# A change to a kernel

A Trainium2 kernel in raw Bass. Each change is traced through the code before it is run; then its result is given, and at the end why.

## The inputs

From the reference program:

~~~python
kernel_name = 'mk_vit_tower_postln_d1_tok_img1024_r4_6b3ebd'
~~~

The reference program's inputs, by name, type and shape:

~~~text
x: float32 [16, 3, 96, 96]
L0_tok_W_lin: float32 [256, 768]
L0_tok_b_lin: float32 [256]
L0_tok_class_token: float32 [1, 1, 256]
L0_tok_position_embeddings: float32 [1, 37, 256]
L0_attn_Wq: float32 [256, 1024]
L0_attn_Wk: float32 [256, 1024]
L0_attn_Wv: float32 [256, 512]
L0_attn_Wa: float32 [256, 8]
L0_attn_Wb: float32 [256, 8]
L0_attn_Wg: float32 [256, 512]
L0_attn_Wo: float32 [512, 256]
L0_attn_A_log: float32 [8]
L0_attn_dt_bias: float32 [8]
L0_attn_conv_q: float32 [1024, 4]
L0_attn_conv_k: float32 [1024, 4]
L0_attn_conv_v: float32 [512, 4]
L0_attn_o_norm_w: float32 [64]
L0_ffn_weight_q: int8 [256, 256]
L0_ffn_weight_scale: float32 [256]
L0_ffn_bias: float32 [256]
~~~

## The kernel

This version passes the check below. Parts that the changes do not touch are left out, as marked.

~~~python
from contextlib import ExitStack
import numpy as np
import concourse.bass as bass
from concourse import mybir
F32 = mybir.dt.float32
BF16 = mybir.dt.bfloat16
I8 = mybir.dt.int8
I32 = mybir.dt.int32
ALU = mybir.AluOpType
ACT = mybir.ActivationFunctionType
AX = mybir.AxisListType
P = 128
NSEQ, T = 16, 37
NCP = NSEQ // 2
SEAT = 64
NTOK = NSEQ * T
HSEQ = NSEQ // 2
HTOK = HSEQ * T
D = 256
DC = D // P
NF = 6
NPATCH = T - 1
HPATCH = HSEQ * NPATCH
H, KD, VD = 8, 128, 64
NPAIR = H // 2
NCH = 2 * H
KS = 4
ROWS = SEAT + T
XW = 2 * T
DROWS = 48
BETA_ROW = 32
EPS_NORM2 = 1e-12
EPS_RMS = 1e-5
EPS_LN = 1e-5
EPS_Q = 1e-6
EULER = float(np.e)
MAGIC = 12582912.0
WARM = 8
CUTS = (0, 8, 18, 28, T)
FIRST_STEP = T - 1
OUT_ROWS = ((28, T), (18, 28), (8, 18), (4, 8), (0, 4))
NDRAM = 3
NOUT = len(OUT_ROWS)
PIECES = ((0, 512), (512, NTOK))
FIRST_PIECES = ((0, HTOK), (HTOK, 512), (512, NTOK))
N_FIRST = 13 + NOUT
N_ZEROED = N_FIRST + 3
NT = 5
TAIL = NTOK - (NT - 1) * P
GROUPS = ((0, 1), (2, 3), (4,))
NG = len(GROUPS)
LN_STEPS = tuple(2 * len(g) + 1 for g in GROUPS)
Q_STEPS = tuple(len(g) + 2 for g in GROUPS)
def rows_of(n):
    return P if n < NT - 1 else TAIL
def group_of(n):
    return n // 2
def vit_layer(nc, xT, wlin, wq, wk, wv, wg, wab, wo, pos, vecs, taps, adt, onw, idn, wffn, fvec, out):
    with ExitStack() as ctx:
        def sb(name, shape, dt=F32):
            return ctx.enter_context(nc.sbuf_tensor(name, shape, dt))
        def bank2(name):
            return ctx.enter_context(nc.psum_tensor(name, [P, 2, 512], F32))
        def sem(name):
            return ctx.enter_context(nc.semaphore(name))
        def scratch(name, shape):
            return nc.dram_tensor(name, shape, F32, kind="Internal").ap()
        z_rows = scratch("z_rows", (BETA_ROW + H, NTOK))
        e_rows = scratch("e_rows", (H, 2, NCP, DROWS, XW))
        w_rows = [scratch(f"w_rows{j}", (2, hi - lo, SEAT, T)) for j, (lo, hi) in enumerate(OUT_ROWS[:NDRAM])]
        x_sb = sb("x_sb", [P, 2, NF, HPATCH])
        wlin_sb = sb("wlin_sb", [P, NF, D])
        ident = sb("ident", [P, P])
        pos_sb = sb("pos_sb", [P, DC, T])
        vec_sb = sb("vec_sb", [P, 2, DC])
        tap_sb = sb("tap_sb", [P, NPAIR * 5 * KS])
        wab_sb = sb("wab_sb", [P, DC, BETA_ROW + H])
        adt_sb = sb("adt_sb", [P, 2])
        onw_sb = sb("onw_sb", [P, 1])
        wkq_sb = sb("wkq_sb", [P, 2, NPAIR, DC, 2 * KD])
        wv_sb = sb("wv_sb", [P, NPAIR, DC, 2 * VD])
        wg_sb = sb("wg_sb", [P, NPAIR, DC, 2 * VD])
        wo_sb = sb("wo_sb", [P, NPAIR, D])
        wf8 = sb("wf8", [P, DC * D // 4], I32)
        wf = sb("wf", [P, DC, D], BF16)
        fv_sb = sb("fv_sb", [P, 2, D])
        idb16 = sb("idb16", [P, P], BF16)
        hT = sb("hT", [P, DC, NTOK])
        clsp = sb("clsp", [P, DC])
        posb = sb("posb", [P, DC, NPATCH])
        conv = [sb(f"conv{j}", [P, NTOK]) for j in range(3)]
        KQ = sb("KQ", [P, H, NSEQ, 2, T])
        squares = sb("squares", [P, H, NTOK])
        qsq = [squares[:, j, :] for j in range(H)]
        e_sb = [sb(f"e_sb{j}", [P, NCP * XW]) for j in range(3)]
        z_sb = sb("z_sb", [BETA_ROW + H, NTOK])
        za, zb, zabs, ztanh, btanh, zpos, alpha_pos, alpha_neg, alpha_row, beta = [
            sb(n, [P, T]) for n in ("za", "zb", "zabs", "ztanh", "btanh", "zpos", "alpha_pos", "alpha_neg", "alpha_row", "beta")]
        expA = sb("expA", [P, 1])
        euler = sb("euler", [P, 1])
        silu_warm = sb("silu_warm", [P, 1])
        diag = sb("diag", [P, T * T])
        dec = sb("dec", [P, T * T])
        X = sb("X", [P, T, 2, T])
        n2c, rk2, cs, nk, rn = [sb(n, [P, T]) for n in ("n2c", "rk2", "cs", "nk", "rn")]
        tmp = sb("tmp", [P, 19 * 18])
        Ls = sb("Ls", [P, T, T])
        half_c = sb("half_c", [P, 1])
        Wout = [sb(f"Wout{j}", [P, hi - lo, T]) for j, (lo, hi) in enumerate(OUT_ROWS)]
        Wt = sb("Wt", [ROWS, NCP, H, T])
        xv = [sb(f"xv{j}", [P, NTOK]) for j in range(2)]
        vdiag = sb("vdiag", [P, NPAIR * KS, P])
        vT = [sb(f"vT{j}", [P, NSEQ * SEAT]) for j in range(2)]
        Vt = wkq_sb[:, :, :, :, :].rearrange("p a b c d -> p (a b c d)").rearrange("p (q n c) -> p q n c", q=NPAIR, c=P)
        ones = sb("ones", [P, VD])
        blk = sb("blk", [P, P])
        nqe = x_sb[:, :, :, :].rearrange("p a f n -> p (a f n)")[:, 0:NPAIR * NTOK].rearrange("p (q t) -> p q t", t=NTOK)
        gateT = sb("gateT", [P, NPAIR, NTOK])
        norm_tiles = squares[:, NPAIR:2 * NPAIR, :].rearrange("p q (x t) -> p (q x) t", x=2)
        osq = [norm_tiles[:, j, :] for j in range(2)]
        rs_o = [norm_tiles[:, 2 + j, :] for j in range(6)]
        OT = squares[:, 0:NPAIR, :]
        mq_bias = sb("mq_bias", [P, 1])
        q_bias = sb("q_bias", [P, 1])
        mhalf_c = sb("mhalf_c", [P, 4])
        kq_flat = KQ[:, :, :, :, :].rearrange("p h n x t -> p (h n x t)")
        def tiles_in(j):
            return kq_flat[:, j * NT * D:(j + 1) * NT * D].rearrange("p (n d) -> p n d", d=D)
        h1, h1b, hr, f2, x2, res = [tiles_in(j) for j in range(6)]
        alpha = wlin_sb[:, :, :].rearrange("p j d -> p (j d)")[:, 0:T * T].rearrange("p (s t) -> p s t", t=T)
        wlin_flat = wlin_sb[:, :, :].rearrange("p j d -> p (j d)").bitcast(BF16)
        hq = wlin_flat[:, 0:NT * D].rearrange("p (n d) -> p n d", d=D)
        hqT = wlin_flat[:, NT * D:2 * NT * D].rearrange("p (n c t) -> p n c t", c=DC, t=P)
        st1 = sb("st1", [P, NT, 6])
        mv1 = sb("mv1", [P, NT, 2])
        rs1 = sb("rs1", [P, NT])
        amax = sb("amax", [P, NT])
        qs = sb("qs", [P, NT])
        rqs = sb("rqs", [P, NT])
        st2 = sb("st2", [P, NT, 6])
        mv2 = sb("mv2", [P, NT, 2])
        ve = sb("ve", [P, 2, NT])
        rs2 = sb("rs2", [P, NT])
        nm1 = sb("nm1", [P, NT])
        nmr = sb("nmr", [P, NT])
        warm = sb("warm", [P, 512], BF16)
        PB = [bank2(f"PB{j}") for j in range(3)]
        SC = bank2("SC")
        def flat(j):
            return PB[j][:, :, :].rearrange("p a b -> p (a b)")[:, 0:NTOK]
        BANK = [PB[j][:, x, :] for j in range(3) for x in range(2)] + [SC[:, 0, :]]
        PX = [BANK[n // 2][0:rows_of(n), n % 2 * D:n % 2 * D + D] for n in range(NT)]
        PF = PX
        PO = BANK[3:7]
        PSS = SC[:, 1, 0:HTOK]
        PQT = [PO[group_of(n)].bitcast(BF16)[:, (n % 2) * DC * P:(n % 2 + 1) * DC * P].rearrange("p (c t) -> p c t", c=DC)[:, :, 0:rows_of(n)]
               for n in range(NT)]
        small_loaded = sem("small_loaded")
        patch_loaded = [sem(f"patch_loaded{j}") for j in range(NF)]
        late_patch_loaded = [sem(f"late_patch_loaded{j}") for j in range(NF)]
        wk_loaded = [sem(f"wk_loaded{p}") for p in range(NPAIR)]
        wq_loaded = [sem(f"wq_loaded{p}") for p in range(NPAIR)]
        ident_loaded = sem("ident_loaded")
        wv_loaded = sem("wv_loaded")
        wg_loaded = sem("wg_loaded")
        tail_loaded = sem("tail_loaded")
        zeroed = sem("zeroed")
        warm_zeroed = sem("warm_zeroed")
        patch_done = sem("patch_done")
        h_step = sem("h_step")
        z_done = sem("z_done")
# ... lines 172 to 202 left out
        unit_taken = sem("unit_taken")
# ... lines 204 to 213 left out
        ss_done = sem("ss_done")
        ssn_made = sem("ssn_made")
        rsl_made = sem("rsl_made")
        rs_made = sem("rs_made")
        og_made = sem("og_made")
        ot_made = sem("ot_made")
        wo_ready = sem("wo_ready")
        ffn_weights_made = sem("ffn_weights_made")
# ... lines 222 to 242 left out
        def by_parity(x):
            return x.rearrange("p (n s t) -> p s n t", s=2, t=T)
        W_READS = 16 * 2 * NDRAM
        W_DIRECT = 16 * 2 * sum(hi - lo for lo, hi in OUT_ROWS[NDRAM:])
        block = ctx.enter_context(nc.Block())
        def steps_before(s):
            return 2 * (FIRST_STEP - s)
        def e_store(q, h, par):
            return q.dma_start(e_rows[h, par].rearrange("n s c -> s n c"),
                               e_sb[h % 3][par * SEAT:par * SEAT + DROWS, :].rearrange("s (n c) -> s n c", c=XW))
        def x_read(q, h):
            return q.dma_start(X[h:P:H, :, :, :].rearrange("p s x t -> p (s x t)"),
                               e_rows[h].rearrange("x n s c -> (x n) (s c)")[:, 0:T * XW])
        def w_store(q, j, par):
            return q.dma_start(w_rows[j][par].rearrange("s p t -> p s t"), Wout[j][par * SEAT:(par + 1) * SEAT, :, :])
        def w_read(q, j, par):
            lo, hi = OUT_ROWS[j]
            return q.dma_start(Wt[par * SEAT + lo:par * SEAT + hi, :, :, :].rearrange("s n h t -> s (n h t)"),
                               w_rows[j][par].rearrange("s p t -> s (p t)"))
        def w_row(q, j, par, s):
            to = par * SEAT + s
            return q.dma_start(Wt[to:to + 1, :, :, :].rearrange("s n h t -> s (n h t)"),
                               Wout[j][par * SEAT:(par + 1) * SEAT, s - OUT_ROWS[j][0], :])
# ... lines 266 to 302 left out
            def rows_back(j):
                sp.wait_ge(w_stored[j], 32)
                for par in range(2):
                    w_read(sp, j, par).then_inc(w_early, 16)
            def rows_direct(j):
                sp.wait_ge(wout_made[j], 1)
                for s in range(*OUT_ROWS[j]):
                    w_row(sp, j, 0, s).then_inc(w_last, 16)
# ... lines 311 to 327 left out
        def _(gp):
            gp.memset(diag[:, :], 0.0).then_inc(zeroed, 1)
            for j in range(2):
                gp.memset(vT[j][:, :].rearrange("p (n s) -> p n s", s=SEAT)[:, :, T:], 0.0).then_inc(zeroed, 1)
            gp.memset(ones[:, :], 1.0).then_inc(zeroed, 1)
            gp.memset(blk[:, :], 0.0).then_inc(zeroed, 1)
            for j in range(NOUT):
                gp.memset(Wout[j][:, :, :], 0.0).then_inc(zeroed, 1)
            gp.memset(mq_bias[:, :], -EPS_NORM2 * EPS_RMS).then_inc(zeroed, 1)
            gp.memset(q_bias[:, :], EPS_NORM2 * EPS_RMS).then_inc(zeroed, 1)
            gp.memset(mhalf_c[:, :], -0.5).then_inc(zeroed, 1)
            gp.memset(half_c[:, :], 0.5).then_inc(zeroed, 1)
# ... lines 340 to 348 left out
            def tap_diagonals():
                gp.wait_ge(ident_loaded, 16)
                gp.wait_ge(small_loaded, 16 * 5)
                for p in range(NPAIR):
                    for d in range(KS):
                        i = (p * 5 + 4) * KS + KS - 1 - d
                        gp.tensor_scalar(vdiag[:, p * KS + d, :], ident[:, :], tap_sb[:, i:i + 1], None, ALU.mult).then_inc(vdiag_made, 1)
            def square_q(h):
                gp.wait_ge(silu_done, 2 * h + 2)
                q = KQ[:, h, :, 1, :]
                gp.tensor_tensor(qsq[h].rearrange("p (n t) -> p n t", t=T), q, q, ALU.mult).then_inc(qsq_made, 1)
            def out_weights():
                gp.wait_ge(tail_loaded, 16 * 4)
                gp.tensor_scalar(wo_sb[:, :, :], wo_sb[:, :, :], onw_sb[:, 0:1], None, ALU.mult).then_inc(wo_ready, 1)
            def ffn_weights():
                gp.tensor_copy(wf[:, :, :].rearrange("p c n -> p (c n)"), wf8[:, :].bitcast(I8)).then_inc(ffn_weights_made, 1)
                gp.wait_ge(ident_loaded, 16)
                gp.tensor_copy(idb16[:, :], ident[:, :]).then_inc(ffn_weights_made, 1)
            def decays():
                gp.wait_ge(small_loaded, 16 * 5)
                gp.tensor_tensor(expA[:, :], euler[:, :], adt_sb[:, 0:1], ALU.pow).then_inc(adt_exp, 1)
                gp.wait_ge(alpha_act, 2)
                gp.tensor_scalar(ztanh[:, :], ztanh[:, :], 0.5, 0.5, ALU.mult, ALU.add).then_inc(alpha_pool, 1)
                gp.wait_ge(alpha_pool, 1)
                gp.wait_ge(adt_exp, 1)
                gp.tensor_tensor(alpha_neg[:, :], ztanh[:, :], expA[:, :].broadcast_to([P, T]), ALU.pow).then_inc(alpha_pool, 1)
                gp.wait_ge(zpos_made, 1)
                gp.tensor_tensor(alpha_pos[:, :], euler[:, :].broadcast_to([P, T]), zpos[:, :], ALU.pow).then_inc(alpha_pool, 1)
                gp.wait_ge(alpha_pool, 3)
                gp.tensor_tensor(alpha_row[:, :], alpha_neg[:, :], alpha_pos[:, :], ALU.mult).then_inc(alpha_pool, 1)
            def row_norm():
                gp.wait_ge(solve_pre, 3)
                gp.tensor_tensor(nk[:, :], n2c[:, :], half_c[:, :].broadcast_to([P, T]), ALU.pow).then_inc(nk_made, 1)
                gp.wait_ge(nk_made, 1)
                gp.tensor_tensor(rn[:, :], cs[:, :], nk[:, :], ALU.mult).then_inc(rn_made, 1)
            def row_out(j):
                lo, hi = OUT_ROWS[j]
                t0 = max(c for c in CUTS if c <= lo)
                gp.wait_ge(rn_made, 1)
                gp.wait_ge(zeroed, N_ZEROED)
                gp.wait_ge(solve_step, steps_before(lo))
                gp.tensor_tensor(Wout[j][:, :, t0:], X[:, lo:hi, 1, t0:], rn[:, lo:hi].unsqueeze(2).broadcast_to([P, hi - lo, T - t0]),
                                 ALU.mult).then_inc(wout_made[j], 1)
            gp.wait_ge(zeroed, N_ZEROED)
            gp.wait_ge(patch_done, 2 * DC)
# ... lines 394 to 403 left out
            def deviation(g, norm):
                step, rs, made = ((ln1_step, rs1, rs1_made), (ln2_step, rs2, rs2_made))[norm]
                t = slice(GROUPS[g][0], GROUPS[g][-1] + 1)
                gp.wait_ge(step[g], LN_STEPS[g])
                gp.tensor_tensor(rs[:, t], ve[:, norm, t], mhalf_c[:, 0:len(GROUPS[g])], ALU.pow).then_inc(made, 1)
            def with_bias(n):
                gp.wait_ge(h1_made, n + 1)
                r = rows_of(n)
                gp.tensor_tensor(h1b[0:r, n, :], h1[0:r, n, :], fv_sb[0:r, 1, :], ALU.add).then_inc(h1b_made, 1)
            def residual(n):
                gp.wait_ge(scaled_made, n + 1)
                gp.wait_ge(h1b_made, n + 1)
                gp.tensor_tensor(x2[:, n, :], f2[:, n, :], h1b[:, n, :], ALU.add).then_inc(x2_made[0], 1)
            deviation(0, 0)
            with_bias(0)
# ... lines 419 to 430 left out
        def _(act):
# ... lines 432 to 436 left out
            def bank_of(c):
                return flat((c + 2) % 3)
            def tap0(c):
                act.wait_ge(proj_done, c + 1)
                if c > 2:
                    act.wait_ge(silu_done, c - 2)
                i = ((c // 4) * 5 + c % 4) * KS + KS - 1
                act.activation(conv[c % 3][:, :], bank_of(c), ACT.Copy,
                               scale=tap_sb[:, i:i + 1]).then_inc(conv0_made, 1)
            def silu(c):
                act.wait_ge(tapped, 3 * c + 3)
                act.activation(KQ[:, c // 2, :, c % 2, :], conv[c % 3][:, :].rearrange("p (n t) -> p n t", t=T), ACT.Silu).then_inc(silu_done, 1)
            def copy_e(h):
                act.wait_ge(scores_done, h + 1)
                if h > 2:
                    act.wait_ge(e_stored[(h - 3) % 2], 32 * ((h - 3) // 2 + 1))
                act.activation(e_sb[h % 3][:, :].rearrange("p (b c) -> p b c", b=2), SC[:, :, 0:NCP * XW // 2], ACT.Copy).then_inc(e_copied, 1)
            def unit_bank(u):
                return flat(u % 3)
            def copy_xv(p):
                act.wait_ge(unit_done, p + 1)
                if p > 1:
                    act.wait_ge(vconv_done, p - 1)
                act.activation(xv[p % 2][:, :], unit_bank(p), ACT.Copy).then_inc(xv_copied, 1)
            def silu_v(p):
                act.wait_ge(vconv_done, p + 1)
                if p > 1:
                    act.wait_ge(vtrans_done, p - 1)
                act.activation(vT[p % 2][:, :].rearrange("p (b n s) -> p b n s", b=2, s=SEAT)[:, :, :, 0:T],
                               PB[p % 3][:, :, 0:HTOK].rearrange("p b (n t) -> p b n t", t=T), ACT.Silu).then_inc(v_silu, 1)
            def scaled_l(first, last):
                for s in range(first, last - 1, -1):
                    if s == FIRST_STEP:
                        act.wait_ge(solve_pre, 3)
                    if s + 1 in CUTS[1:]:
                        act.wait_ge(decayed, len(CUTS) - CUTS.index(s + 1))
                    act.activation(Ls[:, s, 0:s], X[:, 0:s, 0, s], ACT.Copy, scale=cs[:, s:s + 1]).then_inc(l_scaled, 1)
            def copy_vt(p):
                act.wait_ge(vtrans_done, p + 1)
                act.activation(Vt[0:ROWS, p, :, :].rearrange("p (b n) c -> p b (n c)", b=2), SC[0:ROWS, :, :], ACT.Copy).then_inc(v_copied, 1)
            def gate(p, u):
                act.wait_ge(unit_done, u + 1)
                act.activation(gateT[:, p, :], unit_bank(u), ACT.Silu).then_inc(unit_taken, 1)
            def q_floor(p, u):
                act.wait_ge(unit_done, u + 1)
                act.activation(nqe[:, p, :], unit_bank(u), ACT.Relu, bias=mq_bias[:, 0:1],
                               scale=EPS_RMS).then_inc(unit_taken, 1)
            act.wait_ge(small_loaded, 16 * 5)
            act.activation(silu_warm[:, :], adt_sb[:, 0:1], ACT.Silu)
            tap0(0)
            act.wait_ge(z_done, 1)
            act.activation(z_sb[:, :].rearrange("p (a n) -> p a n", a=2), SC[0:BETA_ROW + H, :, 0:HTOK], ACT.Copy).then_inc(z_copied, 1)
            tap0(1)
            silu(0)
# ... lines 491 to 495 left out
            act.wait_ge(z_loaded, 16 * 4)
            act.activation(zabs[:, :], za[:, :], ACT.Abs, bias=adt_sb[:, 1:2]).then_inc(zabs_made, 1)
            act.activation(btanh[:, :], zb[:, :], ACT.Tanh, scale=0.5).then_inc(alpha_act, 1)
            act.wait_ge(zabs_made, 1)
            act.activation(ztanh[:, :], zabs[:, :], ACT.Tanh, scale=0.5).then_inc(alpha_act, 1)
            silu(3)
            copy_e(0)
# ... lines 503 to 515 left out
            silu(9)
            copy_e(3)
            tap0(11)
            silu(10)
            tap0(12)
            silu(11)
            copy_e(4)
            tap0(13)
            silu(12)
            copy_e(5)
            tap0(14)
            silu(13)
            tap0(15)
            act.wait_ge(alpha_pool, 4)
            act.wait_ge(alpha_zeroed, 1)
            act.activation(alpha[:, :, 1:], alpha_row[:, 1:].unsqueeze(1).broadcast_to([P, T, T - 1]), ACT.Copy).then_inc(alpha_spread, 1)
            silu(14)
            copy_e(6)
            silu(15)
            copy_xv(0)
            copy_e(7)
            act.wait_ge(e_copied, H)
            e_store(act, H - 1, 1).then_inc(late_e_stored, 16)
            copy_xv(1)
            silu_v(0)
            copy_xv(2)
            scaled_l(FIRST_STEP, 29)
            silu_v(1)
            copy_vt(0)
            copy_xv(3)
            scaled_l(28, 20)
            silu_v(2)
            copy_vt(1)
            silu_v(3)
            copy_vt(2)
            scaled_l(19, 1)
            copy_vt(3)
            for p in range(NPAIR):
                gate(p, 4 + p)
            for p in range(NPAIR):
                q_floor(p, 8 + p)
            def square_o(i):
                act.wait_ge(o_done, i + 1)
                if i > 1:
                    act.wait_ge(ss_done, i - 1)
                for s in range(2):
                    act.activation(by_parity(osq[i % 2])[:, s], PO[(2 * i + s) % 4][:, 0:HTOK // 2].rearrange("p (n t) -> p n t", t=T),
                                   ACT.Square).then_inc(osq_made, 1)
            def log_ss(i):
                act.wait_ge(ssn_made, i + 1)
                act.activation(rs_o[i % 6], rs_o[i % 6], ACT.Ln, bias=q_bias[:, 0:1]).then_inc(rsl_made, 1)
            def inverse_root(i):
                act.wait_ge(rsl_made, i + 1)
                act.activation(rs_o[i % 6], rs_o[i % 6], ACT.Exp, scale=-0.5).then_inc(rs_made, 1)
            def norm1(n):
                act.wait_ge(nm1_made, group_of(n) + 1)
                r = rows_of(n)
                act.activation(h1[0:r, n, :], PX[n], ACT.Identity, bias=nm1[0:r, n:n + 1],
                               scale=rs1[0:r, n:n + 1]).then_inc(h1_made, 1)
            def rounded(n):
                g, r = group_of(n), rows_of(n)
                act.wait_ge(q_step[g], Q_STEPS[g])
                act.activation(hr[0:r, n, :], h1[0:r, n, :], ACT.Copy, bias=MAGIC, scale=rqs[0:r, n:n + 1]).then_inc(hr_made, 1)
            def integers(n):
                r = rows_of(n)
                act.wait_ge(hr_made, n + 1)
                act.activation(hq[0:r, n, :], hr[0:r, n, :], ACT.Copy, bias=-MAGIC).then_inc(hq_made, 1)
            def norm2(n):
                act.wait_ge(nmr_made, 1)
                act.activation(res[:, n, :], x2[:, n, :], ACT.Identity, bias=nmr[:, n:n + 1],
                               scale=rs2[:, n:n + 1]).then_inc(res_made, 1)
            for j in range(NDRAM, NOUT):
                act.wait_ge(wout_made[j], 1)
                for s in range(*OUT_ROWS[j]):
                    w_row(act, j, 1, s).then_inc(w_last, 16)
            act.activation(silu_warm[:, :], expA[:, :], ACT.Ln)
            square_o(0)
            square_o(1)
            log_ss(0)
            square_o(2)
            log_ss(1)
            square_o(3)
            log_ss(2)
            square_o(4)
            log_ss(3)
            square_o(5)
            log_ss(4)
            square_o(6)
            inverse_root(0)
            square_o(7)
            for i in range(1, 5):
                inverse_root(i)
            for i in range(5, 8):
                log_ss(i)
            for i in range(5, 8):
                inverse_root(i)
            norm1(0)
            norm1(1)
            rounded(0)
            rounded(1)
            integers(0)
            integers(1)
            norm1(2)
            norm1(3)
            norm1(4)
            rounded(2)
            rounded(3)
            integers(2)
            integers(3)
            rounded(4)
            integers(4)
            norm2(0)
            norm2(1)
        @block.vector
        def _(dve):
            dve.memset(warm[:, :], 0.0).then_inc(warm_zeroed, 1)
            dve.wait_ge(small_loaded, 16 * 5)
            for m in range(DC):
                dve.tensor_scalar(posb[:, m, :], pos_sb[:, m, 1:T], vec_sb[:, 0, m:m + 1], None, ALU.add).then_inc(h_step, 1)
            dve.tensor_tensor(clsp[:, :], vec_sb[:, 1, :], pos_sb[:, :, 0], ALU.add).then_inc(h_step, 1)
            dve.wait_ge(h_step, 3)
            hv = hT[:, :, :].rearrange("p c (n t) -> p c n t", t=T)
            for m in range(DC):
                dve.tensor_copy(hv[:, m, :, 0], clsp[:, m:m + 1].broadcast_to([P, NSEQ])).then_inc(h_step, 1)
            for half in range(2):
                for m in range(DC):
                    dve.wait_ge(patch_done, half * DC + m + 1)
                    src = PB[m][:, half, 0:HPATCH].rearrange("p (n t) -> p n t", t=NPATCH)
                    dve.tensor_tensor(hv[:, m, half * HSEQ:(half + 1) * HSEQ, 1:T], src,
                                      posb[:, m:m + 1, :].broadcast_to([P, HSEQ, NPATCH]),
                                      ALU.add).then_inc(h_step, 1)
            def conv_taps(c):
                y = conv[c % 3][:, :].rearrange("p (n t) -> p n t", t=T)
                x = flat((c + 2) % 3).rearrange("p (n t) -> p n t", t=T)
                for d in range(1, KS):
                    if d == 1:
                        dve.wait_ge(conv0_made, c + 1)
                    else:
                        dve.wait_ge(tapped, 3 * c + d - 1)
                    i = ((c // 4) * 5 + c % 4) * KS + KS - 1 - d
                    dve.scalar_tensor_tensor(y[:, :, d:], x[:, :, 0:T - d], tap_sb[:, i:i + 1], y[:, :, d:],
                                             ALU.mult, ALU.add).then_inc(tapped, 1)
            conv_taps(0)
            conv_taps(1)
            conv_taps(2)
            conv_taps(3)
            dve.wait_ge(z_loaded, 16 * 4)
            dve.tensor_scalar(zpos[:, :], za[:, :], adt_sb[:, 1:2], 0.0, ALU.add, ALU.max).then_inc(z_step, 1)
            dve.wait_ge(z_step, 1)
            dve.wait_ge(adt_exp, 1)
            dve.tensor_scalar(zpos[:, :], zpos[:, :], expA[:, 0:1], -1.0, ALU.mult, ALU.mult).then_inc(zpos_made, 1)
            conv_taps(4)
            conv_taps(5)
            conv_taps(6)
            conv_taps(7)
            dve.wait_ge(alpha_act, 1)
            dve.tensor_scalar(beta[:, :], btanh[:, :], 1.0, None, ALU.add).then_inc(beta_dve, 1)
            for c in range(8, 12):
                conv_taps(c)
# ... lines 675 to 679 left out
            dve.wait_ge(zeroed, N_ZEROED)
            dve.tensor_tensor_scan(dec[:, :], alpha[:, :, :].rearrange("p s t -> p (s t)"), diag[:, :], 0.0, ALU.mult, ALU.add).then_inc(decay_scanned, 1)
            dve.wait_ge(x_loaded, 16 * H)
            x_flat = X[:, :, :, :].rearrange("p s x t -> p (s x t)")
            dve.tensor_scalar(n2c[:, :], x_flat[:, 0:T * XW:XW + 1], EPS_NORM2, None, ALU.max).then_inc(solve_pre, 1)
            dve.wait_ge(solve_pre, 1)
            dve.reciprocal(rk2[:, :], n2c[:, :]).then_inc(solve_pre, 1)
            dve.wait_ge(solve_pre, 2)
            dve.wait_ge(beta_dve, 1)
            dve.tensor_tensor(cs[:, :], rk2[:, :], beta[:, :], ALU.mult).then_inc(solve_pre, 1)
            dve.wait_ge(decay_scanned, 1)
            def decay(b):
                lo, hi = CUTS[b], CUTS[b + 1]
                part = X[:, 0:hi, :, lo:hi]
                dve.tensor_tensor(part, part, dec[:, :].rearrange("p (s t) -> p s t", t=T)[:, 0:hi, lo:hi]
                                  .unsqueeze(2).broadcast_to([P, hi, 2, hi - lo]), ALU.mult).then_inc(decayed, 1)
            for b in range(len(CUTS) - 2, -1, -1):
                decay(b)
            def solve(s):
                rows = T - s
                if s + 1 in CUTS[1:]:
                    dve.wait_ge(decayed, len(CUTS) - CUTS.index(s + 1))
                if s < FIRST_STEP:
                    dve.wait_ge(solve_step, steps_before(s))
                dve.wait_ge(l_scaled, FIRST_STEP - s + 1)
                part = tmp[:, 0:s * rows].rearrange("p (s t) -> p s t", t=rows)
                dve.tensor_tensor(part, X[:, s:s + 1, 1, s:T].broadcast_to([P, s, rows]),
                                  Ls[:, s, 0:s].unsqueeze(2).broadcast_to([P, s, rows]), ALU.mult).then_inc(solve_step, 1)
                dve.wait_ge(solve_step, steps_before(s) + 1)
                dve.tensor_tensor(X[:, 0:s, 1, s:T], X[:, 0:s, 1, s:T], part, ALU.subtract).then_inc(solve_step, 1)
            def late_row_out(j):
                lo, hi = OUT_ROWS[j]
                dve.wait_ge(rn_made, 1)
                dve.wait_ge(zeroed, N_ZEROED)
                dve.wait_ge(solve_step, steps_before(lo))
                dve.tensor_tensor(Wout[j][:, :, :], X[:, lo:hi, 1, :], rn[:, lo:hi].unsqueeze(2).broadcast_to([P, hi - lo, T]),
                                  ALU.mult).then_inc(wout_made[j], 1)
            for s in range(FIRST_STEP, OUT_ROWS[NDRAM][0], -1):
                solve(s)
            late_row_out(NDRAM)
            for s in range(OUT_ROWS[NDRAM][0], 0, -1):
                solve(s)
            late_row_out(NDRAM + 1)
            def gated(i):
                p, half = i % NPAIR, i // NPAIR
                t = slice(half * HTOK, (half + 1) * HTOK)
                dve.wait_ge(unit_taken, p + 1)
                for s in range(2):
                    dve.wait_ge(osq_made, 2 * i + s + 1)
                    dve.tensor_tensor(by_parity(OT[:, p, t])[:, s], PO[(2 * i + s) % 4][:, 0:HTOK // 2].rearrange("p (n t) -> p n t", t=T),
                                      by_parity(gateT[:, p, t])[:, s], ALU.mult).then_inc(og_made, 1)
            def with_floor(i):
                p, half = i % NPAIR, i // NPAIR
                t = slice(half * HTOK, (half + 1) * HTOK)
                dve.wait_ge(ss_done, i + 1)
                dve.wait_ge(unit_taken, NPAIR + p + 1)
                if i > 5:
                    dve.wait_ge(ot_made, i - 5)
                dve.tensor_tensor(rs_o[i % 6], PSS, nqe[:, p, t], ALU.add).then_inc(ssn_made, 1)
            def normed(i):
                p, half = i % NPAIR, i // NPAIR
                t = slice(half * HTOK, (half + 1) * HTOK)
                dve.wait_ge(rs_made, i + 1)
                dve.wait_ge(og_made, 2 * i + 2)
                dve.tensor_tensor(OT[:, p, t], OT[:, p, t], rs_o[i % 6], ALU.mult).then_inc(ot_made, 1)
            def moments(g, norm, step):
                st, mv = ((st1, mv1), (st2, mv2))[norm]
                k = len(GROUPS[g])
                t = slice(GROUPS[g][0], GROUPS[g][-1] + 1)
                for i, n in enumerate(GROUPS[g]):
                    r = rows_of(n)
                    dve.wait_ge(step[g], i + 1)
                    dve.bn_aggr(mv[0:r, n, :], st[0:r, n, :]).then_inc(step[g], 1)
                dve.wait_ge(step[g], 2 * k)
                dve.tensor_scalar(ve[:, norm, t], mv[:, t, 1], EPS_LN, None, ALU.add).then_inc(step[g], 1)
            def bank_full(n):
                return min(n // 2 * 2 + 2, NT)
            def stats(g):
                for n in GROUPS[g]:
                    r = rows_of(n)
                    dve.wait_ge(x1_done, bank_full(n))
                    dve.bn_stats(st1[0:r, n, :], PX[n]).then_inc(ln1_step[g], 1)
                moments(g, 0, ln1_step)
            def centre(g, mv, rs, nm, made, done):
                t = slice(GROUPS[g][0], GROUPS[g][-1] + 1)
                dve.wait_ge(made, g + 1)
                dve.scalar_tensor_tensor(nm[:, t], mv[:, t, 0], -1.0, rs[:, t], ALU.mult, ALU.mult).then_inc(done, 1)
            def q_scale(g):
                t = slice(GROUPS[g][0], GROUPS[g][-1] + 1)
                for n in GROUPS[g]:
                    r = rows_of(n)
                    dve.wait_ge(h1_made, n + 1)
                    dve.tensor_reduce(amax[0:r, n:n + 1], h1[0:r, n, :], AX.X, ALU.max, apply_absolute_value=True).then_inc(q_step[g], 1)
                dve.wait_ge(q_step[g], len(GROUPS[g]))
                dve.tensor_scalar(qs[:, t], amax[:, t], EPS_Q, 1.0 / 127.0, ALU.max, ALU.mult).then_inc(q_step[g], 1)
                dve.wait_ge(q_step[g], len(GROUPS[g]) + 1)
                dve.reciprocal(rqs[:, t], qs[:, t]).then_inc(q_step[g], 1)
            def clip(g):
                for n in GROUPS[g]:
                    dve.wait_ge(qT_done, GROUPS[g][-1] + 1)
                    dve.tensor_scalar(hqT[:, n, :, 0:rows_of(n)], PQT[n], -128.0, 127.0, ALU.max, ALU.min).then_inc(hqT_made, 1)
            def scaled(g):
                for n in GROUPS[g]:
                    r = rows_of(n)
                    dve.wait_ge(ffn_done, bank_full(n))
                    dve.scalar_tensor_tensor(f2[0:r, n, :], PF[n], qs[0:r, n:n + 1], fv_sb[0:r, 0, :],
                                             ALU.mult, ALU.mult).then_inc(scaled_made, 1)
            def residuals(g):
                for n in GROUPS[g]:
                    r = rows_of(n)
                    dve.wait_ge(scaled_made, n + 1)
                    dve.wait_ge(h1b_made, n + 1)
                    dve.tensor_tensor(x2[0:r, n, :], f2[0:r, n, :], h1b[0:r, n, :], ALU.add).then_inc(x2_made[g], 1)
            def stats2(g):
                for i, n in enumerate(GROUPS[g]):
                    r = rows_of(n)
                    dve.wait_ge(x2_made[g], i + 1)
                    dve.bn_stats(st2[0:r, n, :], x2[0:r, n, :]).then_inc(ln2_step[g], 1)
                moments(g, 1, ln2_step)
            def late_norm2(g):
                dve.wait_ge(rs2_made, g + 1)
                for n in GROUPS[g]:
                    r = rows_of(n)
                    dve.tensor_scalar(res[0:r, n, :], x2[0:r, n, :], mv2[0:r, n, 0:1], rs2[0:r, n:n + 1],
                                      ALU.subtract, ALU.mult).then_inc(late_res_made, 1)
            gated(0)
            gated(1)
            with_floor(0)
            gated(2)
            with_floor(1)
            gated(3)
            with_floor(2)
            gated(4)
            with_floor(3)
            gated(5)
            with_floor(4)
            gated(6)
            with_floor(5)
            normed(0)
            gated(7)
            normed(1)
            with_floor(6)
            normed(2)
            with_floor(7)
            normed(3)
            normed(4)
            normed(5)
            stats(0)
            normed(6)
            normed(7)
            centre(0, mv1, rs1, nm1, rs1_made, nm1_made)
            q_scale(0)
            stats(1)
            stats(2)
            clip(0)
            centre(1, mv1, rs1, nm1, rs1_made, nm1_made)
            centre(2, mv1, rs1, nm1, rs1_made, nm1_made)
            scaled(0)
            q_scale(1)
            q_scale(2)
            stats2(0)
            clip(1)
            clip(2)
            centre(0, mv2, rs2, nmr, rs2_made, nmr_made)
            scaled(1)
            residuals(1)
            scaled(2)
            residuals(2)
            stats2(1)
            stats2(2)
            late_norm2(1)
            late_norm2(2)
        @block.tensor
        def _(pe):
            pe.wait_ge(warm_zeroed, 1)
            for i in range(WARM):
                pe.matmul((SC, PB[2], PB[1], PB[0])[i // 2][:, i % 2, :], warm[:, 0:P], warm[:, :], start=True, stop=True)
            for half in range(2):
                for j in range(NF):
                    if half == 0:
                        pe.wait_ge(patch_loaded[j], 32)
                    else:
                        pe.wait_ge(late_patch_loaded[j], 16)
                    for m in range(DC):
                        mm = pe.matmul(PB[m][:, half, 0:HPATCH], wlin_sb[:, j, m * P:(m + 1) * P],
                                       x_sb[:, half, j, :], start=(j == 0), stop=(j == NF - 1))
                        if j == NF - 1:
                            mm.then_inc(patch_done, 1)
            def project(c):
                p, h, x = c // 4, c // 2 % 2, c % 2
                pe.wait_ge((wk_loaded, wq_loaded)[x][p], 16)
                if c > 2:
                    pe.wait_ge(tapped, 3 * (c - 2))
                for lo, hi in FIRST_PIECES if c == 0 else PIECES:
                    if c == 0:
                        pe.wait_ge(h_step, 7 if hi == HTOK else 9)
                    for k in range(DC):
                        mm = pe.matmul(flat((c + 2) % 3)[:, lo:hi], wkq_sb[:, x, p, k, h * KD:(h + 1) * KD],
                                       hT[:, k, lo:hi], start=(k == 0), stop=(k == DC - 1))
                mm.then_inc(proj_done, 1)
            def scores(h):
                pe.wait_ge(silu_done, 2 * h + 2)
                if h == 0:
                    pe.wait_ge(z_copied, 1)
                else:
                    pe.wait_ge(e_copied, h)
                for n in range(NCP):
                    for s in range(2):
                        mm = pe.matmul(SC[s * SEAT:s * SEAT + T, n // 4, (n % 4) * XW:(n % 4 + 1) * XW], KQ[:, h, 2 * n + s, 0, :],
                                       KQ[:, h, 2 * n + s, :, :].rearrange("p x t -> p (x t)"), start=True, stop=True)
                mm.then_inc(scores_done, 1)
            def alpha_beta():
                for half in range(2):
                    for k in range(DC):
                        mm = pe.matmul(SC[0:BETA_ROW + H, half, 0:HTOK], wab_sb[:, k, :],
                                       hT[:, k, half * HTOK:(half + 1) * HTOK], start=(k == 0), stop=(k == DC - 1))
                mm.then_inc(z_done, 1)
            def unit_free(u):
                if u < 3:
                    pe.wait_ge(tapped, 3 * (NCH - 2 + u))
                elif u < 7:
                    pe.wait_ge(v_silu, u - 2)
                else:
                    pe.wait_ge(unit_taken, u - 6)
            def from_h(u, p, wt):
                unit_free(u)
                for lo, hi in PIECES:
                    for k in range(DC):
                        mm = pe.matmul(flat(u % 3)[:, lo:hi], wt[:, p, k, :], hT[:, k, lo:hi], start=(k == 0), stop=(k == DC - 1))
                mm.then_inc(unit_done, 1)
            def v_convolved(p):
                pe.wait_ge(vdiag_made, NPAIR * KS)
                pe.wait_ge(xv_copied, p + 1)
                for half in range(2):
                    t = slice(half * HTOK, (half + 1) * HTOK)
                    x = xv[p % 2][:, t].rearrange("p (n t) -> p n t", t=T)
                    y = PB[p % 3][:, half, 0:HTOK].rearrange("p (n t) -> p n t", t=T)
                    for d in range(KS):
                        mm = pe.matmul(y[:, :, d:], vdiag[:, p * KS + d, :], x[:, :, 0:T - d], start=(d == 0), stop=(d == KS - 1))
                mm.then_inc(vconv_done, 1)
            def q_norms(u, p):
                pe.wait_ge(qsq_made, 2 * p + 2)
                unit_free(u)
                for lo, hi in PIECES:
                    for h in range(2):
                        mm = pe.matmul(flat(u % 3)[h * VD:(h + 1) * VD, lo:hi], ones[:, :], qsq[2 * p + h][:, lo:hi], start=True, stop=True)
                mm.then_inc(unit_done, 1)
            def v_trans(p):
                pe.wait_ge(v_silu, p + 1)
                if p == 0:
                    pe.wait_ge(e_copied, H)
                else:
                    pe.wait_ge(v_copied, p)
                for n in range(NCP):
                    mm = pe.transpose(SC[0:ROWS, n // 4, (n % 4) * P:(n % 4 + 1) * P], vT[p % 2][:, n * P:n * P + ROWS], ident[:, :])
                mm.then_inc(vtrans_done, 1)
            pe.wait_ge(small_loaded, 16 * 5)
# ... lines 937 to 987 left out
            def keep_busy(count):
                for _ in range(count):
                    pe.matmul(PO[0], warm[:, 0:P], warm[:, :], start=True, stop=True)
            def stay_awake(count):
                for _ in range(count):
                    pe.matmul(SC[:, 1, HTOK:512], warm[:, 0:P], warm[:, 0:512 - HTOK], start=True, stop=True)
            def output(i):
                p, half = i % NPAIR, i // NPAIR
                pe.wait_ge(v_copied, NPAIR)
                pe.wait_ge(w_early, W_READS)
                pe.wait_ge(w_last, W_DIRECT)
                if i > 1:
                    pe.wait_ge(og_made, 2 * i - 2)
                for n in range(half * NCP // 2, (half + 1) * NCP // 2):
                    for s in range(2):
                        r = slice(s * SEAT, s * SEAT + T)
                        at = (n - half * NCP // 2) * T
                        for h in range(2):
                            mm = pe.matmul(PO[(2 * i + s) % 4][h * VD:(h + 1) * VD, at:at + T], Vt[r, p, n, h * VD:(h + 1) * VD],
                                           Wt[r, n, 2 * p + h, :], start=True, stop=True)
                mm.then_inc(o_done, 1)
            def square_sums(i):
                pe.wait_ge(osq_made, 2 * i + 2)
                if i > 0:
                    pe.wait_ge(ssn_made, i)
                else:
                    pe.wait_ge(v_copied, NPAIR)
                pe.matmul(PSS, blk[:, :], osq[i % 2], start=True, stop=True).then_inc(ss_done, 1)
            def out_project(i, tiles):
                p = i % NPAIR
                pe.wait_ge(wo_ready, 1)
                pe.wait_ge(ot_made, i + 1)
                for n in tiles:
                    t = slice(n * P, n * P + rows_of(n))
                    last = p == NPAIR - 1
                    mm = pe.matmul(PX[n], OT[:, p, t], wo_sb[:, p, :], start=False, stop=(last and n not in (0, 2)))
                    if last:
                        mm.then_inc(x1_done, 1)
            def q_trans(n):
                r = rows_of(n)
                pe.wait_ge(hq_made, n + 1)
                for c in range(DC):
                    mm = pe.transpose(PQT[n][:, c, :], hq[0:r, n, c * P:(c + 1) * P], idb16[0:r, 0:r])
                mm.then_inc(qT_done, 1)
            def ffn(n):
                pe.wait_ge(hqT_made, n + 1)
                for c in range(DC):
                    mm = pe.matmul(PF[n], hqT[:, n, c, 0:rows_of(n)], wf[:, c, :], start=(c == 0), stop=(c == DC - 1))
                mm.then_inc(ffn_done, 1)
            pe.wait_ge(ffn_weights_made, 2)
            for s in range(12, 1, -1):
                pe.wait_ge(solve_step, steps_before(s))
                keep_busy(3 if s > 5 else 2)
            pe.wait_ge(wout_made[NOUT - 1], 1)
            keep_busy(12)
            output(0)
            output(1)
            square_sums(0)
            output(2)
            square_sums(1)
            output(3)
            square_sums(2)
            output(4)
            square_sums(3)
            output(5)
            square_sums(4)
            output(6)
            square_sums(5)
            output(7)
            square_sums(6)
            out_project(0, (0, 1))
            square_sums(7)
            for i in range(1, NPAIR):
                out_project(i, (0, 1))
            out_project(4, (2, 3, 4))
            stay_awake(24)
            for i in range(5, 8):
                out_project(i, (2, 3))
            for i in range(5, 8):
                out_project(i, (4,))
            for g in range(NG):
                for n in GROUPS[g]:
                    q_trans(n)
                for n in GROUPS[g]:
                    ffn(n)
def by_pair(w, width):
    return w.reshape(DC, P, NPAIR, width).transpose(2, 1, 0, 3)
def kernel(**inputs):
    import concourse.bacc as bacc
    from concourse.bass_utils import run_bass_kernel_spmd as run
    a = {k: np.asarray(v) for k, v in inputs.items()}
    g = lambda n: a["L0_" + n]
    x = a["x"].reshape(NSEQ, 3, 6, 16, 6, 16).transpose(1, 3, 5, 0, 2, 4).reshape(NF, P, 2, HPATCH).transpose(2, 0, 1, 3)
    wlin = g("tok_W_lin").T.reshape(NF, P, D)
    pos = g("tok_position_embeddings")[0].T.reshape(DC, P, T).transpose(1, 0, 2)
    vecs = np.stack([g("tok_b_lin").reshape(DC, P).T, g("tok_class_token").reshape(DC, P).T], 1)
    ck = g("attn_conv_k").reshape(NPAIR, 2, KD, KS)
    cq = g("attn_conv_q").reshape(NPAIR, 2, KD, KS)
    cv = g("attn_conv_v").reshape(NPAIR, 2 * VD, KS)
    taps = np.stack([ck[:, 0], cq[:, 0], ck[:, 1], cq[:, 1], cv], 1)
    wab = np.zeros((D, BETA_ROW + H), np.float32)
    wab[:, 0:H] = g("attn_Wa")
    wab[:, BETA_ROW:] = g("attn_Wb")
    adt = np.tile(np.stack([g("attn_A_log"), g("attn_dt_bias")], 1), (NSEQ, 1))
    arrays = {
        "xT": x, "wlin": wlin,
        "wq": by_pair(g("attn_Wq"), 2 * KD), "wk": by_pair(g("attn_Wk"), 2 * KD),
        "wv": by_pair(g("attn_Wv"), 2 * VD).transpose(1, 0, 2, 3), "wg": by_pair(g("attn_Wg"), 2 * VD).transpose(1, 0, 2, 3),
        "wab": wab.reshape(DC, P, BETA_ROW + H).transpose(1, 0, 2),
        "wo": g("attn_Wo").reshape(NPAIR, P, D).transpose(1, 0, 2), "pos": pos, "vecs": vecs,
        "taps": taps.transpose(2, 0, 1, 3).reshape(P, -1),
        "adt": adt,
        "onw": np.concatenate([g("attn_o_norm_w")] * 2).reshape(P, 1),
        "idn": np.eye(P, dtype=np.float32),
        "wffn": np.ascontiguousarray(g("ffn_weight_q").T.reshape(DC, P, D).transpose(1, 0, 2)).reshape(P, DC * D).view(np.int32),
        "fvec": np.stack([g("ffn_weight_scale"), g("ffn_bias")]),
    }
    arrays = {k: np.ascontiguousarray(v) for k, v in arrays.items()}
    nc = bacc.Bacc("TRN2", target_bir_lowering=False, num_devices=1)
    args = [nc.dram_tensor(k, v.shape, mybir.dt.from_np(v.dtype), kind="ExternalInput").ap() for k, v in arrays.items()]
    out = nc.dram_tensor("out_rows", (NTOK, D), F32, kind="ExternalOutput").ap()
    vit_layer(nc, *args, out)
    r = run(nc, [arrays], core_ids=[0])
    return np.ascontiguousarray(r.results[0]["out_rows"].reshape(NSEQ, T, D))
~~~

## The check

Each version is built for the chip and then run in the instruction-level simulator with its race detector on. The run must end, and the outputs must be finite and agree with the reference within bounds. A version can fail by a data race, a semaphore race, a deadlock, NaN or inf, wrong values, a read of memory that it has not written, or a refusal by the build. The simulator fills memory that was never written with NaN and refuses most reads of bytes that still belong to an earlier tile.

## Change 1, to the kernel above

~~~diff
--- before.py
+++ after.py
@@ -117,8 +117,8 @@
         nqe = x_sb[:, :, :, :].rearrange("p a f n -> p (a f n)")[:, 0:NPAIR * NTOK].rearrange("p (q t) -> p q t", t=NTOK)
         gateT = sb("gateT", [P, NPAIR, NTOK])
         norm_tiles = squares[:, NPAIR:2 * NPAIR, :].rearrange("p q (x t) -> p (q x) t", x=2)
-        osq = [norm_tiles[:, j, :] for j in range(2)]
-        rs_o = [norm_tiles[:, 2 + j, :] for j in range(6)]
+        osq = [vT[j][:, 0:HTOK] for j in range(2)]
+        rs_o = [norm_tiles[:, j, :] for j in range(2 * NPAIR)]
         OT = squares[:, 0:NPAIR, :]
         mq_bias = sb("mq_bias", [P, 1])
         q_bias = sb("q_bias", [P, 1])
@@ -563,10 +563,10 @@
                                    ACT.Square).then_inc(osq_made, 1)
             def log_ss(i):
                 act.wait_ge(ssn_made, i + 1)
-                act.activation(rs_o[i % 6], rs_o[i % 6], ACT.Ln, bias=q_bias[:, 0:1]).then_inc(rsl_made, 1)
+                act.activation(rs_o[i], rs_o[i], ACT.Ln, bias=q_bias[:, 0:1]).then_inc(rsl_made, 1)
             def inverse_root(i):
                 act.wait_ge(rsl_made, i + 1)
-                act.activation(rs_o[i % 6], rs_o[i % 6], ACT.Exp, scale=-0.5).then_inc(rs_made, 1)
+                act.activation(rs_o[i], rs_o[i], ACT.Exp, scale=-0.5).then_inc(rs_made, 1)
             def norm1(n):
                 act.wait_ge(nm1_made, group_of(n) + 1)
                 r = rows_of(n)
@@ -601,13 +601,11 @@
             square_o(5)
             log_ss(4)
             square_o(6)
-            inverse_root(0)
+            log_ss(5)
             square_o(7)
-            for i in range(1, 5):
-                inverse_root(i)
-            for i in range(5, 8):
-                log_ss(i)
-            for i in range(5, 8):
+            log_ss(6)
+            log_ss(7)
+            for i in range(8):
                 inverse_root(i)
             norm1(0)
             norm1(1)
@@ -733,15 +731,13 @@
                 t = slice(half * HTOK, (half + 1) * HTOK)
                 dve.wait_ge(ss_done, i + 1)
                 dve.wait_ge(unit_taken, NPAIR + p + 1)
-                if i > 5:
-                    dve.wait_ge(ot_made, i - 5)
-                dve.tensor_tensor(rs_o[i % 6], PSS, nqe[:, p, t], ALU.add).then_inc(ssn_made, 1)
+                dve.tensor_tensor(rs_o[i], PSS, nqe[:, p, t], ALU.add).then_inc(ssn_made, 1)
             def normed(i):
                 p, half = i % NPAIR, i // NPAIR
                 t = slice(half * HTOK, (half + 1) * HTOK)
                 dve.wait_ge(rs_made, i + 1)
                 dve.wait_ge(og_made, 2 * i + 2)
-                dve.tensor_tensor(OT[:, p, t], OT[:, p, t], rs_o[i % 6], ALU.mult).then_inc(ot_made, 1)
+                dve.tensor_tensor(OT[:, p, t], OT[:, p, t], rs_o[i], ALU.mult).then_inc(ot_made, 1)
             def moments(g, norm, step):
                 st, mv = ((st1, mv1), (st2, mv2))[norm]
                 k = len(GROUPS[g])
@@ -815,18 +811,12 @@
             with_floor(4)
             gated(6)
             with_floor(5)
-            normed(0)
             gated(7)
-            normed(1)
             with_floor(6)
-            normed(2)
             with_floor(7)
-            normed(3)
-            normed(4)
-            normed(5)
+            for i in range(8):
+                normed(i)
             stats(0)
-            normed(6)
-            normed(7)
             centre(0, mv1, rs1, nm1, rs1_made, nm1_made)
             q_scale(0)
             stats(1)
@@ -1055,12 +1045,12 @@
             square_sums(5)
             output(7)
             square_sums(6)
-            out_project(0, (0, 1))
             square_sums(7)
-            for i in range(1, NPAIR):
+            pe.wait_ge(ssn_made, 8)
+            stay_awake(16)
+            for i in range(NPAIR):
                 out_project(i, (0, 1))
             out_project(4, (2, 3, 4))
-            stay_awake(24)
             for i in range(5, 8):
                 out_project(i, (2, 3))
             for i in range(5, 8):
~~~

### Trace

1. The diff, hunk by hunk.
 - Views: `osq[j]` moves from `norm_tiles` 0 and 1 to `vT[j][:, 0:HTOK]`. `rs_o` becomes eight views, `norm_tiles` 0 to 7 (`squares[:, 4:8, :]`).
 - `log_ss`, `inverse_root`, `with_floor`, `normed`: index `i % 6` becomes `i`. `with_floor` loses its `ot_made` wait.
 - ACT order: logs 5, 6, 7 come before all eight `inverse_root`.
 - DVE order: all `normed` come after `with_floor(7)` and before `stats(0)`.
 - PE order: `out_project(0, (0, 1))` moves after `square_sums(7)`. A wait `ssn_made >= 8` and `stay_awake(16)` are added, and `stay_awake(24)` is removed.

2. Shapes. `vT[j]` is `[P, 1024]` F32 and HTOK is 296, so the slice fits. `by_parity` splits 296 into n=4, s=2, t=37, which matches the four-sequence PO view. `norm_tiles` has 4 × 2 = 8 tiles of 296, so `rs_o[7]` is the last. ACT writes SBUF and PE reads it as a moving operand of 296 columns, under 512. Both are legal, and no allocation grows.

3. Do the old vT contents still have readers when `square_o(0)` writes? The printed readers are the transposes of `v_trans`; p=2 reads vT[0] and p=3 reads vT[1]. `square_o(0)` waits `o_done >= 1`. `output(0)` sits behind `pe.wait_ge(v_copied, NPAIR)`, and the fourth `copy_vt` waits `vtrans_done >= 4`. All transposes and all `silu_v` writes are therefore complete.

4. The GpSimd memset of vT covers columns T: of each 64-column seat, some of them inside 0:296. Is it ordered before the ACT square write? `late_row_out` waits `zeroed >= N_ZEROED`, its `wout_made` releases the `w_row` DMAs, `output` waits `w_last` at W_DIRECT, and `o_done` releases ACT. The chain covers the memset completely.

5. Reuse of osq. `square_o(2)` overwrites vT[0] after `ss_done >= 1`, that is after `square_sums(0)` has read it. `square_o(4)` waits for 3 and `square_o(7)` for 6, so `square_sums(5)`, the last reader of vT[1], is complete. `square_sums(i)` waits `osq_made >= 2*i + 2`, both parity halves, so all 296 columns are written.

6. First writes to rs_o. `rs_o[0]` and `rs_o[1]` lie in squares[4], which is `qsq[4]`, read by `q_norms` for p=2. `with_floor(0)` waits only for `unit_taken >= 5`, which by itself covers p=0. Could the p=2 read still be in flight? `square_sums(0)` waits `osq_made >= 2`, and ACT issues `square_o` after every `q_floor`, each having waited `unit_done` up to 12 (u = 8 + 3, plus 1). The last q_norms matmuls are thus complete before `ss_done` reaches 1, which `with_floor(0)` waits for. The GpSimd squaring is before them through `qsq_made`. The same reasoning holds for squares[5] to squares[7].

7. The removed `ot_made` wait. It guarded `with_floor(6)` and `with_floor(7)` against tiles that `normed(0)` and `normed(1)` had still to read. Tiles 6 and 7 are now their own, written once. The in-place steps keep their chain: `ssn_made >= i+1`, then `rsl_made >= i+1`, then `rs_made >= i+1`. No tile is read before its add.

8. Deadlock, early and middle trips. `log_ss(0)` needs `with_floor(0)`, after `gated(1)`, which needs `osq_made` 4 from `square_o(1)`; ACT issues that before the log. In the middle, `log_ss(4)` needs `with_floor(4)` after `gated(5)`, hence `osq_made` 12, given by `square_o(5)` ahead of it.

9. Last trips. `log_ss(5)` needs ssn_made 6. `with_floor(5)` follows `gated(6)`, needing osq_made 14 from `square_o(6)`, issued just before, and `ss_done` 6. `square_sums(5)` needs osq_made 12 and ssn_made 5. `output(7)` needs og_made 12, from `gated(5)`. `square_o(7)` needs o_done 8 and ss_done 6, both available. `gated(7)` needs osq_made 16. `with_floor(6)` needs ss_done 7, whose matmul needs osq_made 14 and ssn_made 6. `with_floor(7)` needs ss_done 8, whose matmul needs osq_made 16 and ssn_made 7. None of these needs `ot_made` or `rs_made`.

10. After that, PE's new wait for ssn_made 8 is met by `with_floor(7)`, which DVE issues before `normed(0)`. ACT runs logs 6 and 7 and all roots, DVE raises ot_made to 8, and PE's `out_project(0)` to `out_project(3)` need 1 to 4. `stats(0)` needs x1_done 2, raised by i=3 for tiles 0 and 1. The final values 4 and 5 come from i=7. No cycle appears.

11. Added `stay_awake(16)`. It writes `SC[:, 1, HTOK:512]` with start=True, in the bank of PSS. The Trainium skill's PSUM page says that two engines in one bank and quadrant collide even on disjoint columns, and that `first_mm` clears the bits of the whole bank. The last DVE reader of that bank is `with_floor(7)`, closed by ssn_made 8; no partial sum is open there, because each square sum is a single matmul. PX banks are BANK 0, 1, 2 (PB0 both, PB1 first), so accumulation there keeps its bits. `SC[:, 0]` is PO[3] and a different bank, so a DVE or ACT access there is separate.

12. Accumulation into PX with start=False depends on seeding matmuls that are not in the printed code. The moved `out_project(0)` still precedes i=1 and comes later than before, with no printed PE instruction between that touches banks 0 to 2. The seed's effect is unchanged. DVE's `stats(0)` reads bank 0 while PE may write banks 1 and 2, again disjoint.

13. OT. `normed(i)` multiplies after `og_made >= 2*i + 2`. Tile 2 (tokens 256 to 383) spans both halves; it is projected from i=4 on, when `normed(0)` and `normed(4)` are complete, and likewise for later pairs. Values match the earlier arithmetic.

14. Weighing. No fault was found. The riskiest new access is the reuse of vT as the square buffer under a memset, ACT writes and PE transposes; `pe.wait_ge(v_copied, NPAIR)` ahead of `o_done` closes it, with the `w_last` chain for the memset. Next is `stay_awake` in the PSS bank, closed by `pe.wait_ge(ssn_made, 8)`. The forecast is a pass.

Verdict before the run: it passes the check (chance of passing: 94 in 100).

### Result

The version passed the check.

## Why change 1 passed

A near version failed with a data race:

~~~text
PsumBankConflict: PSUM bank conflict (core 0): DVE READ(SC) and the earlier PE WRITE(SC) both use PSUM bank 7, partitions 0-31, and nothing orders them: the earlier instruction is PE instruction #545 and engine DVE is only synchronized with PE instructions through #529.
Prior Instruction I-1836 :  PE Matmult out=[dt.float32@SC_set+808:[[1024, 128], [1, 216]]] in=[dt.bfloat16@warm_set:[[512, 128], [1, 216]], dt.bfloat16@warm_set:[[512, 128], [1, 128]]] start_tensor_calc=True stop_tensor_calc=True tile_size=(128, 128) tile_position=(0, 0) 
[cut]
~~~

From that version to this one:

~~~diff
--- before.py
+++ after.py
@@ -1047,4 +1047,5 @@
             square_sums(6)
             square_sums(7)
+            pe.wait_ge(ssn_made, 8)
             stay_awake(16)
             for i in range(NPAIR):
~~~

The change could most easily have broken in the PSS bank. `stay_awake` writes `SC[:, 1, HTOK:512]` and PSS is `SC[:, 1, 0:HTOK]`: different columns, same bank. The Trainium skill's PSUM page says two engines in one bank and quadrant collide even on disjoint columns, and the checker's message applies the same rule.

`square_sums(7)` waits for `osq_made` 16 and only for `ssn_made` 7, so on its own it leaves the read by `with_floor(7)` still to come. The new `pe.wait_ge(ssn_made, 8)` holds the dummy matmuls until that read is complete.

The near version differs by that line alone. Its message shows a PE write at `SC_set+808`, which is 512 + 296, with 216 columns: a `stay_awake` matmul. A DVE read of SC is synchronized only through PE #529. The gap from #529 to #545 is 16, so the pair is likely the last of the 16 dummies against `with_floor(7)`, whose only direct wait on PE is for `ss_done` 8.

In the kernel before the change, `stay_awake(24)` followed `out_project(4, (2, 3, 4))`. That waits for `ot_made` 5, raised by `normed(4)`, which DVE runs after `with_floor(7)`. The change removed that cover, and the wait replaces it.

On a chip. No chip run of this version is shown, and a pass in the simulator leaves that open.

The trace in hindsight. The forecast was right. Step 11 decided it: it named the shared bank, the disjoint columns and the `ssn_made` 8 wait, and the near version's message confirms that hazard.

Step 5 has one false phrase, "`square_sums(5)`, the last reader of vT[1]". `square_sums(7)` also reads `osq[1]`; `square_sums(5)` is only the latest reader before `square_o(7)` writes. The conclusion stands.

Steps 3 and 6 rest partly on left-out PE lines that call `v_trans` and `q_norms`, and step 12 on the left-out PX seeding. The pass settles in the simulator that reusing vT and the former query squares is ordered, and that the new order does not deadlock.

To carry over. When dummy matmuls are moved into a PSUM bank that another engine reads, check that PE waits for that engine's last read of the bank and quadrant, even where the columns differ, because the old position may have had that order from a later semaphore.
